# First version of a fused layernorm, 16-head causal attention and gated feed-forward block, written for five engines with hand-placed semaphores

A Trainium2 kernel in raw Bass, reviewed for correctness before it was run.

## The reference

~~~python
import numpy as np
import jax
import jax.numpy as jnp
def _softmax(x, axis=-1):
    return jax.nn.softmax(x, axis=axis)
def _gelu(x):
    return jax.nn.gelu(x, approximate=True)
def _silu(x):
    return jax.nn.silu(x)
def _sigmoid(x):
    return jax.nn.sigmoid(x)
def _layernorm(x, axis=-1, eps=1e-05):
    m = jnp.mean(x, axis=axis, keepdims=True)
    v = jnp.var(x, axis=axis, keepdims=True)
    return (x - m) / jnp.sqrt(v + eps)
def _scatter_add(tgt, idx, src, axis=0):
    return tgt.at[idx].add(src)
def _segment_sum(src, seg, n):
    return jax.ops.segment_sum(src, seg, n)
kernel_name = 'mk_prb_d1_jaxref_r8_ce2649'
def setup_inputs(seed: int=0):
    np.random.seed(seed)
    _w = jnp.asarray
    def _L0_attn_setup():
        import jax, jax.numpy as jnp
        import numpy as np
        N_HEADS = 16
        D_HEAD = 128
        D_MODEL = 256
        MAXLEN = 256
        key = jax.random.key(seed)
        ks = jax.random.split(key, 9)
        b, t = (2, 256)
        hd = N_HEADS * D_HEAD
        init = 0.02
        return {'x': jax.random.normal(ks[0], (b, t, D_MODEL), dtype=jnp.float32), 'Wq': jax.random.normal(ks[1], (D_MODEL, hd), dtype=jnp.float32) * init, 'bq': jnp.zeros((hd,), dtype=jnp.float32), 'Wk': jax.random.normal(ks[2], (D_MODEL, hd), dtype=jnp.float32) * init, 'bk': jnp.zeros((hd,), dtype=jnp.float32), 'Wv': jax.random.normal(ks[3], (D_MODEL, hd), dtype=jnp.float32) * init, 'bv': jnp.zeros((hd,), dtype=jnp.float32), 'Wo': jax.random.normal(ks[4], (hd, D_MODEL), dtype=jnp.float32) * init, 'bo': jnp.zeros((D_MODEL,), dtype=jnp.float32)}
    _L0_attn_in = _L0_attn_setup()
    def _L0_ffn_setup():
        import jax, jax.numpy as jnp
        import numpy as np
        DIM_IN = 256
        DIM_HIDDEN = 1024
        key = jax.random.key(seed)
        k_x, k_g, k_u, k_d = jax.random.split(key, 4)
        s_in = 1.0 / np.sqrt(DIM_IN)
        s_hid = 1.0 / np.sqrt(DIM_HIDDEN)
        x = jax.random.normal(k_x, (4, 256, DIM_IN), dtype=jnp.float32)
        w_gate = jax.random.uniform(k_g, (DIM_HIDDEN, DIM_IN), jnp.float32, -s_in, s_in)
        w_up = jax.random.uniform(k_u, (DIM_HIDDEN, DIM_IN), jnp.float32, -s_in, s_in)
        w_down = jax.random.uniform(k_d, (DIM_IN, DIM_HIDDEN), jnp.float32, -s_hid, s_hid)
        return {'x': x, 'w_gate': w_gate, 'w_up': w_up, 'w_down': w_down}
    _L0_ffn_in = _L0_ffn_setup()
    _d = {'L0_attn_x': _L0_attn_in['x'], 'L0_attn_Wq': _L0_attn_in['Wq'], 'L0_attn_bq': _L0_attn_in['bq'], 'L0_attn_Wk': _L0_attn_in['Wk'], 'L0_attn_bk': _L0_attn_in['bk'], 'L0_attn_Wv': _L0_attn_in['Wv'], 'L0_attn_bv': _L0_attn_in['bv'], 'L0_attn_Wo': _L0_attn_in['Wo'], 'L0_attn_bo': _L0_attn_in['bo'], 'L0_ffn_w_gate': _L0_ffn_in['w_gate'], 'L0_ffn_w_up': _L0_ffn_in['w_up'], 'L0_ffn_w_down': _L0_ffn_in['w_down']}
    _x0 = _d['L0_attn_x']
    _d['L0_attn_x'] = jax.random.normal(jax.random.fold_in(jax.random.key(seed), 1), (4, 1024, 256), dtype=_x0.dtype)
    del _x0
    return _d
def reference(L0_attn_x, L0_attn_Wq, L0_attn_bq, L0_attn_Wk, L0_attn_bk, L0_attn_Wv, L0_attn_bv, L0_attn_Wo, L0_attn_bo, L0_ffn_w_gate, L0_ffn_w_up, L0_ffn_w_down):
    def _L0_attn_ref(x, Wq, bq, Wk, bk, Wv, bv, Wo, bo):
        import jax, jax.numpy as jnp
        import numpy as np
        N_HEADS = 16
        D_HEAD = 128
        D_MODEL = 256
        MAXLEN = 256
        b, t, _ = x.shape
        h, dh = (N_HEADS, D_HEAD)
        scale = 1.0 / np.sqrt(dh).astype(np.float32)
        q = (x @ Wq + bq).reshape(b, h, t, dh)
        k = (x @ Wk + bk).reshape(b, t, h, dh).transpose(0, 2, 3, 1)
        v = (x @ Wv + bv).reshape(b, t, h, dh).transpose(0, 2, 1, 3)
        logits = jnp.einsum('bhtd,bhds->bhts', q, k) * scale
        mask = jnp.triu(jnp.full((t, t), -jnp.inf, dtype=x.dtype), k=1)
        weights = jax.nn.softmax(logits + mask, axis=-1)
        out = jnp.einsum('bhts,bhsd->bhtd', weights, v)
        out = out.transpose(0, 2, 1, 3).reshape(b, t, h * dh)
        return out @ Wo + bo
    def _L0_ffn_ref(x, w_gate, w_up, w_down):
        import jax, jax.numpy as jnp
        import numpy as np
        DIM_IN = 256
        DIM_HIDDEN = 1024
        gate = jnp.einsum('bsd,hd->bsh', x, w_gate)
        up = jnp.einsum('bsd,hd->bsh', x, w_up)
        gated = jax.nn.silu(gate) * up
        return jnp.einsum('bsh,dh->bsd', gated, w_down)
    x = L0_attn_x
    xn = _layernorm(x, axis=-1)
    x = x + _L0_attn_ref(xn, L0_attn_Wq, L0_attn_bq, L0_attn_Wk, L0_attn_bk, L0_attn_Wv, L0_attn_bv, L0_attn_Wo, L0_attn_bo) + _L0_ffn_ref(xn, L0_ffn_w_gate, L0_ffn_w_up, L0_ffn_w_down)
    return x
_drawn_inputs = setup_inputs
def setup_inputs(seed=0):
    import zlib
    import numpy as np
    out = dict(_drawn_inputs(seed))
    spreads = {'L0_attn_bq': (0.0, 0.8),
     'L0_attn_bk': (0.0, 0.8),
     'L0_attn_bv': (0.0, 0.1),
     'L0_attn_bo': (0.0, 0.1)}
    factors = {'L0_attn_Wq': 8.0, 'L0_attn_Wk': 8.0}
    for name, (base, spread) in spreads.items():
        noise = np.random.default_rng([zlib.crc32(name.encode()), seed]).standard_normal(out[name].shape)
        drawn = base * np.exp(spread * noise) if base else spread * noise
        out[name] = jnp.asarray(drawn.astype(out[name].dtype))
    for name, factor in factors.items():
        out[name] = (out[name] * factor).astype(out[name].dtype)
    return out
~~~

## The kernel

A first version; none has passed the check yet.

The kernel computes `x + attention(layernorm(x)) + ffn(layernorm(x))` in two phases that reuse the same SBUF. Phase A normalises, transposes and runs the feed-forward part, leaving `x + bo + ffn` and the transposed activations in DRAM. Phase B runs 64 batch-heads of eight query tiles as a software pipeline with fixed lags, and projections and weight splits fill the gaps according to `plan_pieces` and `plan_splits`. Matmul operands are split into high and low float32r halves and three products are summed, so the result stays near fp32.

~~~python
from contextlib import ExitStack
import numpy as np
import concourse.bass as bass
from concourse import mybir
F32 = mybir.dt.float32
F32R = mybir.dt.float32r
BF16 = mybir.dt.bfloat16
ALU = mybir.AluOpType
ACT = mybir.ActivationFunctionType
AX_X = mybir.AxisListType.X
P = 128
B, T, D = 4, 1024, 256
NH, DH = 16, 128
HD = NH * DH
HID = 1024
KT = D // P
BANK = 512
EPS = 1e-5
SCALE = float(np.float32(1.0) / np.sqrt(np.float32(DH)))
MASKED = -1e30
CH = 512
NC = B * T // CH
CT = CH // P
NT = B * T // P
HT = HID // P
NHD = B * NH
NI = T // P
NG = NHD * NI
NK = NI // 2
QC = 2 * P
GROUP = 4
QTOK = T // NH
RQ = T // QTOK
T_LAG = 2
PV_LAG = 4
Y_LAG = 6
LAST = NG + Y_LAG
HILO = ((0, 0), (0, 1), (1, 0))
T_BANKS = [sum((j + 4) // 4 for j in range(i + 1)) for i in range(NI)]
def t_banks_through(g):
    return T_BANKS[-1] * (g // NI) + T_BANKS[g % NI] if g >= 0 else 0
def plan_pieces():
    before = [("Q", 0, m) for m in range(8)] + [("K", 0, 0), ("K", 0, 1)] + [("V", 0, m) for m in range(4)]
    early, late = {}, {}
    for n in range(NHD):
        r, pair, quad = n % 4, n // 2, n // 4
        e = {i: [] for i in range(NI)}
        l = {i: [] for i in range(NI)}
        batch_end = n % NH == NH - 1
        if n + 1 < NHD:
            at = {0: (1, 3), 1: (0, 2), 2: (1, 3), 3: (0, 1)}[r]
            e[at[0]].append(("K", n + 1, 0))
            e[at[1]].append(("K", n + 1, 1))
        if r == 1 and pair + 1 < NHD // 2:
            for m, i in enumerate((1, 3, 4, 5)):
                e[i].append(("V", pair + 1, m))
        if r == 2 and n % NH != NH - 2 and pair + 1 < NHD // 2:
            for m, (d, i) in enumerate(((e, 5), (e, 6), (e, 7), (l, 7))):
                d[i].append(("V", pair + 1, m))
        if r == 3 and quad + 1 < NHD // GROUP:
            for m in range(8):
                (e if m % 2 == 0 else l)[2 + m // 2].append(("Q", quad + 1, m))
        if batch_end and n + 1 < NHD:
            for m, (d, i) in enumerate(((l, 6), (e, 7), (l, 7), (l, 7))):
                d[i].append(("V", pair + 1, m))
        for i in range(NI):
            early[n * NI + i] = e[i]
            late[n * NI + i] = l[i]
    for pair in range(NHD // 2):
        for k in range(NK):
            g = (2 * pair + 1) * NI + 2 * k + Y_LAG
            early.setdefault(g, []).insert(0, ("y", pair, k))
    order = list(before)
    for g in range(LAST + 1):
        order += early.get(g, []) + late.get(g, [])
    number = {piece: j for j, piece in enumerate(order)}
    return before, early, late, order, number
def plan_splits():
    before = [("Wk", 0), ("Wv", 0), ("Wk", 1)]
    at = {}
    for n in range(NHD):
        r = n % 4
        if n + 2 < NHD:
            at.setdefault((n, 1), []).append(("Wk", n + 2))
        if r == 0:
            at.setdefault((n, 2), []).append(("Wv", n // 2 + 1))
        if r == 1 and n // 2 + 2 < NHD // 2:
            at.setdefault((n, 6), []).append(("Wv", n // 2 + 2))
        if r % 2 == 0:
            at.setdefault((n, 6), []).append(("Wo", n // 2))
    order = list(before)
    for key in sorted(at):
        order += at[key]
    return before, at, {s: j for j, s in enumerate(order)}
def attention_ffn_block(nc, x, Wq, bq, Wk, bk, Wv, bv, Wo, bo, w_gate, w_up, w_down, out):
    before, early, late, pieces, piece_no = plan_pieces()
    splits_before, splits_at, split_no = plan_splits()
    hi_count, c = {}, 0
    for piece in pieces:
        c += piece[0] in "KV"
        hi_count[piece] = c
    xnT_dram = nc.dram_tensor("xnT_dram", [B, 2, P, KT, T], F32, kind="Internal").ap()
    base_dram = nc.dram_tensor("base_dram", [B * T, D], F32, kind="Internal").ap()
    x_rows = x.rearrange("b t d -> (b t) d").rearrange("(n p) d -> p n d", p=P)
    base_rows = base_dram.rearrange("(n p) d -> p n d", p=P)
    out_rows = out.rearrange("b t d -> (b t) d").rearrange("(n p) d -> p n d", p=P)
    Wq_rows = Wq.rearrange("(k p) n -> p k n", p=P)
    Wk_rows = Wk.rearrange("(k p) n -> p k n", p=P)
    Wv_rows = Wv.rearrange("(k p) n -> p k n", p=P)
    Wo_rows = Wo.rearrange("(h p) n -> p h n", p=P)
    ctx = ExitStack()
    with ctx:
        def sb(name, shape, dt, where=ctx):
            return where.enter_context(nc.sbuf_tensor(name, shape, dt))
        def sb2(name, shape, where=ctx):
            return [sb(f"{name}_{part}", shape, F32R, where) for part in ("hi", "lo")]
        def sem(name):
            return ctx.enter_context(nc.semaphore(name))
        ident = sb("ident", [P, P], F32)
        ident_bf = sb("ident_bf", [P, P], BF16)
        mask_bf = sb("mask_bf", [P, P], BF16)
        bias_rows = sb("bias_rows", [3 * NH, P], F32)
        bias = sb("bias", [P, 3 * NH], F32)
        bqs_sb = sb("bqs_sb", [P, RQ], F32)
        bq_sb, bk_sb, bv_sb = (bias[:, j * NH:(j + 1) * NH] for j in range(3))
        a = ExitStack()
        raw_w = sb("raw_w", [P, 3 * KT * HID], F32, a)
        sil = sb("sil", [P, 2, CH], F32, a)
        y_stage = sb("y_stage", [P, 2, 2, D], F32, a)
        wgT = sb2("wgT", [P, KT, HID], a)
        wuT = sb2("wuT", [P, KT, HID], a)
        xnT_a = sb2("xnT_a", [P, 2, KT, CH], a)
        wdT = sb2("wdT", [P, HT, D], a)
        x_sb = sb("x_sb", [P, NT, D], F32, a)
        hid = sb2("hid", [P, 2, HT, CH], a)
        xn_sb = sb("xn_sb", [P, CT, D], F32, a)
        bo_sb = sb("bo_sb", [P, D], F32, a)
        stats = sb("stats", [P, 2, 6], F32, a)
        mean_var = sb("mean_var", [P, NT, 2], F32, a)
        var_eps = sb("var_eps", [P, NT], F32, a)
        std = sb("std", [P, NT], F32, a)
        rstd = sb("rstd", [P, NT], F32, a)
        newton = sb("newton", [P, NT], F32, a)
        a.close()
        wg_raw = raw_w[:, 0:KT * HID].rearrange("p (n d) -> p n d", d=D)
        wu_raw = raw_w[:, KT * HID:2 * KT * HID].rearrange("p (n d) -> p n d", d=D)
        wd_raw = raw_w[:, 2 * KT * HID:3 * KT * HID].rearrange("p (n h) -> p n h", h=HID)
        wq_raw = raw_w[:, 0:KT * HD].rearrange("p (k n) -> p k n", k=KT)
        v = sb2("v", [P, 2, NI, 2 * DH])
        wq = sb2("wq", [P, KT, HD])
        xnT = sb2("xnT", [P, KT, T])
        qT = sb("qT", [P, GROUP, T], F32)
        q = sb2("q", [P, 2, BANK])
        k = sb2("k", [P, 2, T])
        prob = sb("prob", [P, 3, T], F32)
        pT = [sb2("pT_even", [P, NI - 2, QC]), sb2("pT_odd", [P, NI, QC])]
        oT_even = sb2("oT_even", [P, T])
        oT_odd = sb2("oT_odd", [P, 2, QC])
        y = sb("y", [P, NI, D], F32)
        wk_raw = sb("wk_raw", [P, 2, KT, DH], F32)
        wk = sb2("wk", [P, 2, KT, DH])
        wv_raw = sb("wv_raw", [P, KT, 2 * DH], F32)
        wv = sb2("wv", [P, KT, 2 * DH])
        wo_raw = sb("wo_raw", [P, 2, D], F32)
        wo = sb2("wo", [P, 2, D])
        neg_max = sb("neg_max", [P, 4], F32)
        row_sum = sb("row_sum", [P, 4], F32)
        inv_sum = sb("inv_sum", [P, 4], F32)
        def pb(name, cols):
            return ctx.enter_context(nc.psum_tensor(name, [P, cols], F32))
        s_ps = [pb("s_ps0", 2 * BANK), pb("s_ps1", 2 * BANK)]
        t_ps = [pb("t_ps0", BANK), pb("t_ps1", BANK)]
        o_ps = pb("o_ps", BANK)
        m_ps = pb("m_ps", BANK)
        s_x = [sem(f"s_x{n}") for n in range(NC)]
        s_wg, s_wu, s_wd, s_wqraw = sem("s_wg"), sem("s_wu"), sem("s_wd"), sem("s_wqraw")
        s_bias, s_bo = sem("s_bias"), sem("s_bo")
        s_xst = [sem("s_xst0"), sem("s_xst1")]
        s_yst = [sem("s_yst0"), sem("s_yst1")]
        s_xload = [sem("s_xload_hi"), sem("s_xload_lo")]
        s_wkraw = [sem("s_wkraw0"), sem("s_wkraw1")]
        s_wvraw, s_woraw = sem("s_wvraw"), sem("s_woraw")
        s_base = [sem(f"s_base{j}") for j in range(NK)]
        s_out = [sem(f"s_out{j}") for j in range(NK)]
        s_const, s_biasT, s_bcol, s_bqs = sem("s_const"), sem("s_biasT"), sem("s_bcol"), sem("s_bqs")
        s_stat = sem("s_stat")
        s_veps = sem("s_veps")
        s_std = sem("s_std")
        s_xn = sem("s_xn")
        s_ta = sem("s_ta")
        s_tahi = sem("s_tahi")
        s_talo = sem("s_talo")
        s_gate, s_up = sem("s_gate"), sem("s_up")
        s_silu, s_h = sem("s_silu"), sem("s_h")
        s_hidhi, s_hid = sem("s_hidhi"), sem("s_hid")
        s_xbo = sem("s_xbo")
        s_down = sem("s_down")
        s_ffn = sem("s_ffn")
        s_wqhi, s_wq = sem("s_wqhi"), sem("s_wq")
        s_qk = sem("s_qk")
        s_max = sem("s_max")
        s_exp = sem("s_exp")
        s_inv = sem("s_inv")
        s_norm = sem("s_norm")
        s_t = sem("s_t")
        s_thi, s_tlo = sem("s_thi"), sem("s_tlo")
        s_pv = sem("s_pv")
        s_ohi, s_olo = sem("s_ohi"), sem("s_olo")
        s_fill = sem("s_fill")
        s_fillhi = sem("s_fillhi")
        s_piece = sem("s_piece")
        s_qhi, s_q = sem("s_qhi"), sem("s_q")
        s_splithi, s_split = sem("s_splithi"), sem("s_split")
        def waits(eng):
            seen = {}
            def need(s, count):
                if count > seen.get(id(s), 0):
                    seen[id(s)] = count
                    eng.wait_ge(s, count)
            return need
        a_banks = [("wg", j) for j in range(4)] + [("x", 0, kt) for kt in range(KT)]
        a_banks += [("wu", j) for j in range(4)] + [("wd", j) for j in range(4)]
        a_banks += [("x", c, kt) for c in range(1, NC) for kt in range(KT)]
        a_bank_no = {b: j for j, b in enumerate(a_banks)}
        def a_dst(b, part):
            if b[0] == "x":
                return xnT_a[part][:, b[1] % 2, b[2], :]
            if b[0] == "wd":
                return wdT[part][:, 2 * b[1]:2 * b[1] + 2, :].rearrange("p n d -> p (n d)")
            kt, half = divmod(b[1], 2)
            return (wgT if b[0] == "wg" else wuT)[part][:, kt, half * BANK:(half + 1) * BANK]
        def o_slot(n, kc):
            if n % 2 == 0:
                return ([t[:, kc * QC:(kc + 1) * QC] for t in oT_even], ("y", n // 2 - 1, kc) if n >= 2 else None)
            j = (n // 2) * NK + kc - 2
            return ([t[:, kc % 2, :] for t in oT_odd], ("y", j // NK, j % NK) if j >= 0 else None)
        std_groups = [(0, 1), (1, 2), (2, NC)]
        block = ctx.enter_context(nc.Block())
        @block.sync
        def _(eng):
            need = waits(eng)
            def load_x(c):
                eng.dma_start(x_sb[:, c * CT:(c + 1) * CT, :], x_rows[:, c * CT:(c + 1) * CT, :]).then_inc(s_x[c], 16)
            load_x(0)
            eng.dma_start(wg_raw, w_gate.rearrange("(n p) d -> p n d", p=P)).then_inc(s_wg, 16)
            eng.dma_start(wu_raw, w_up.rearrange("(n p) d -> p n d", p=P)).then_inc(s_wu, 16)
            load_x(1)
            eng.dma_start(wd_raw, w_down.rearrange("(n p) h -> p n h", p=P)).then_inc(s_wd, 16)
            eng.dma_start(bo_sb[:, :], bo.partition_broadcast(P)).then_inc(s_bo, 16)
            for c in range(2, NC):
                load_x(c)
            for j, src in enumerate((bq, bk, bv)):
                eng.dma_start(bias_rows[j * NH:(j + 1) * NH, :], src.rearrange("(h p) -> h p", p=P)).then_inc(s_bias, 16)
            def store_xnT(c):
                need(s_talo, a_bank_no[("x", c, KT - 1)] + 1)
                b, half = divmod(c, T // CH)
                for part in range(2):
                    eng.dma_start(xnT_dram[b, part][:, :, half * CH:(half + 1) * CH],
                                  xnT_a[part][:, c % 2, :, :].bitcast(F32)).then_inc(s_xst[c % 2], 16)
            def store_base(c):
                for d in range(2):
                    need(s_ffn, 2 * c + d + 1)
                    t0 = c * CT + 2 * d
                    eng.dma_start(base_rows[:, t0:t0 + 2, :], y_stage[:, d, :, :]).then_inc(s_yst[d], 16)
            store_xnT(0)
            for c in range(NC):
                if c + 1 < NC:
                    store_xnT(c + 1)
                if c == 0:
                    need(s_ta, a_bank_no[("wd", 3)] + 1)
                    eng.dma_start(wq_raw, Wq_rows).then_inc(s_wqraw, 16)
                if c >= 1:
                    store_base(c - 1)
            def load_xnT(b):
                for part in range(2):
                    eng.dma_start(xnT[part][:, :, :].bitcast(F32), xnT_dram[b, part]).then_inc(s_xload[part], 16)
            need(s_up, NC * HT)
            for slot in range(2):
                need(s_xst[slot], 32 * (NC // 2))
            load_xnT(0)
            store_base(NC - 1)
            need(s_down, 2 * NC)
            need(s_ffn, 2 * NC)
            def load_wk(n):
                h = n % NH
                if n >= 2:
                    need(s_split, split_no[("Wk", n - 2)] + 1)
                eng.dma_start(wk_raw[:, n % 2, :, :], Wk_rows[:, :, h * DH:(h + 1) * DH]).then_inc(s_wkraw[n % 2], 16)
            def load_wv(pair):
                h = 2 * pair % NH
                if pair >= 1:
                    need(s_split, split_no[("Wv", pair - 1)] + 1)
                eng.dma_start(wv_raw[:, :, :], Wv_rows[:, :, h * DH:(h + 2) * DH]).then_inc(s_wvraw, 16)
            def load_wo(pair):
                h = 2 * pair % NH
                if pair >= 1:
                    need(s_split, split_no[("Wo", pair - 1)] + 1)
                eng.dma_start(wo_raw[:, :, :], Wo_rows[:, h:h + 2, :]).then_inc(s_woraw, 16)
            def load_base(b, j):
                if b >= 1:
                    need(s_out[j], 16 * b)
                t0 = b * NI + 2 * j
                eng.dma_start(y[:, 2 * j:2 * j + 2, :], base_rows[:, t0:t0 + 2, :]).then_inc(s_base[j], 16)
            def store_out(b, j):
                need(s_piece, piece_no[("y", (b + 1) * NH // 2 - 1, j)] + 1)
                t0 = b * NI + 2 * j
                eng.dma_start(out_rows[:, t0:t0 + 2, :], y[:, 2 * j:2 * j + 2, :]).then_inc(s_out[j], 16)
            load_wk(0)
            load_wv(0)
            load_wk(1)
            load_wo(0)
            for slot in range(2):
                need(s_yst[slot], 16 * NC)
            for j in range(NK):
                load_base(0, j)
            for n in range(NHD):
                r, b = n % 4, n // NH
                if n % NH == 0 and n:
                    for j in range(NK):
                        store_out(b - 1, j)
                        load_base(b, j)
                if n + 2 < NHD:
                    load_wk(n + 2)
                if r == 0:
                    load_wv(n // 2 + 1)
                if r == 1 and n // 2 + 2 < NHD // 2:
                    load_wv(n // 2 + 2)
                if r % 2 == 0 and n:
                    load_wo(n // 2)
                if n % NH == NH - 2 and b + 1 < B:
                    need(s_fill, piece_no[("K", n + 1, 1)] + 1)
                    load_xnT(b + 1)
            for j in range(NK):
                store_out(B - 1, j)
            for j in range(NK):
                need(s_out[j], 16 * B)
        @block.gpsimd
        def _(eng):
            need = waits(eng)
            eng.memset(ident[:, :], 0.0).then_inc(s_const, 1)
            eng.memset(mask_bf[:, :], 0.0).then_inc(s_const, 1)
            need(s_const, 2)
            eng.affine_select(out=ident[:, :], in_=ident[:, :], compare_op=ALU.not_equal, fill=1.0,
                              base=0, pattern=[[-1, P]], channel_multiplier=1).then_inc(s_const, 1)
            eng.affine_select(out=mask_bf[:, :], in_=mask_bf[:, :], compare_op=ALU.is_ge, fill=MASKED,
                              base=0, pattern=[[-1, P]], channel_multiplier=1).then_inc(s_const, 1)
            need(s_const, 4)
            eng.tensor_copy(ident_bf[:, :], ident[:, :]).then_inc(s_const, 1)
            count = {}
            def split(dst, src, sem_hi, sem_lo, index):
                count[id(sem_hi)] = count.get(id(sem_hi), 0) + 1
                eng.tensor_scalar(index(dst[0]), src, 1.0, 1.0, ALU.mult, ALU.mult).then_inc(sem_hi, 1)
                need(sem_hi, count[id(sem_hi)])
                eng.tensor_tensor(index(dst[1]), src, index(dst[0]), ALU.subtract).then_inc(sem_lo, 1)
            for c in range(NC):
                for ht in range(HT):
                    u = c * HT + ht
                    if ht == 0:
                        need(s_xn, c + 1)
                        need(s_bo, 16)
                        for t in range(c * CT, (c + 1) * CT):
                            ins = eng.tensor_tensor(x_sb[:, t, :], x_sb[:, t, :], bo_sb[:, :], ALU.add)
                        ins.then_inc(s_xbo, 1)
                        if c >= 2:
                            need(s_down, 2 * (c - 1))
                    need(s_h, u + 1)
                    split(hid, sil[:, u % 2, :], s_hidhi, s_hid, lambda t: t[:, c % 2, ht, :])
            need(s_wqraw, 16)
            need(s_up, NC * HT)
            for kt in range(KT):
                for half in range(2):
                    cols = slice(half * HD // 2, (half + 1) * HD // 2)
                    split(wq, wq_raw[:, kt, cols], s_wqhi, s_wq, lambda t: t[:, kt, cols])
            need(s_down, 2 * NC)
            need(s_ffn, 2 * NC)
            def split_weight(which):
                what, j = which
                if what == "Wk":
                    need(s_wkraw[j % 2], 16 * (j // 2 + 1))
                    if j >= 2:
                        need(s_fill, piece_no[("K", j - 2, 1)] + 1)
                    split(wk, wk_raw[:, j % 2, :, :], s_splithi, s_split, lambda t: t[:, j % 2, :, :])
                elif what == "Wv":
                    need(s_wvraw, 16 * (j + 1))
                    if j:
                        need(s_fill, piece_no[("V", j - 1, 3)] + 1)
                    split(wv, wv_raw[:, :, :], s_splithi, s_split, lambda t: t[:, :, :])
                else:
                    need(s_woraw, 16 * (j + 1))
                    if j:
                        need(s_fill, piece_no[("y", j - 1, NK - 1)] + 1)
                    split(wo, wo_raw[:, :, :], s_splithi, s_split, lambda t: t[:, :, :])
            def split_q(n, half):
                need(s_piece, piece_no[("Q", n // GROUP, 7)] + 1)
                if n:
                    need(s_qk, NI * (n - 1) + 4 * (half + 1))
                split(q, qT[:, n % GROUP, half * BANK:(half + 1) * BANK], s_qhi, s_q, lambda t: t[:, half, :])
            for which in splits_before:
                split_weight(which)
            split_q(0, 0)
            for g in range(NG + 1):
                if g >= 1:
                    j, L = g - 1, ((g - 1) % NI + 1) * P
                    need(s_inv, j + 1)
                    eng.tensor_scalar(prob[:, j % 3, 0:L], prob[:, j % 3, 0:L], inv_sum[:, j % 4:j % 4 + 1], 1.0,
                                      ALU.mult, ALU.mult).then_inc(s_norm, 1)
                if g == NG:
                    break
                n, i = divmod(g, NI)
                if i == 0:
                    split_q(n, 1)
                for which in splits_at.get((n, i), []):
                    split_weight(which)
                if i == (7 if n % GROUP == GROUP - 1 else 5) and n + 1 < NHD:
                    split_q(n + 1, 0)
        @block.scalar
        def _(eng):
            need = waits(eng)
            def roots(j):
                t0, t1 = std_groups[j][0] * CT, std_groups[j][1] * CT
                need(s_veps, j + 1)
                eng.activation(std[:, t0:t1], var_eps[:, t0:t1], ACT.Sqrt).then_inc(s_std, 1)
            def part_hi(b):
                j = a_bank_no[b]
                need(s_ta, j + 1)
                if b[0] == "x" and b[1] >= 2:
                    need(s_up, (b[1] - 1) * HT)
                    need(s_xst[b[1] % 2], 32 * (b[1] // 2))
                eng.activation(a_dst(b, 0), t_ps[j % 2][:, :], ACT.Copy).then_inc(s_tahi, 1)
            roots(0)
            for b in a_banks[:10]:
                part_hi(b)
            for c in range(NC):
                for ht in range(HT):
                    u = c * HT + ht
                    need(s_gate, u + 1)
                    if u >= 2:
                        need(s_hid, u - 1)
                    eng.activation(sil[:, u % 2, :], s_ps[u % 2][:, 0:CH], ACT.Silu).then_inc(s_silu, 1)
                    if ht == 1 and c + 1 < len(std_groups):
                        roots(c + 1)
                    if ht == 3:
                        if c == 0:
                            for b in a_banks[10:14]:
                                part_hi(b)
                        if c + 1 < NC:
                            for kt in range(KT):
                                part_hi(("x", c + 1, kt))
            need(s_biasT, 1)
            eng.activation(bias[:, :], t_ps[0][:, 0:3 * NH], ACT.Copy).then_inc(s_bcol, 1)
            need(s_bcol, 1)
            eng.activation(bqs_sb[:, :], bq_sb, ACT.Copy, scale=SCALE).then_inc(s_bqs, 1)
            need(s_bqs, 1)
            need(s_ffn, 2 * NC)
            need(s_hid, NC * HT)
            for slot in range(2):
                need(s_yst[slot], 16 * NC)
            def piece_out(piece):
                what, j, m = piece
                if what == "y":
                    return
                need(s_fill, piece_no[piece] + 1)
                if what == "K":
                    if j >= 2:
                        need(s_qk, NI * (j - 1))
                    h = j % NH
                    eng.activation(k[0][:, j % 2, m * BANK:(m + 1) * BANK], m_ps[:, :], ACT.Identity,
                                   bias=bk_sb[:, h:h + 1]).then_inc(s_fillhi, 1)
                elif what == "V":
                    need(s_wq, 4)
                    if j >= 2:
                        need(s_pv, NK * 2 * (j - 1))
                    eng.activation(v[0][:, j % 2, 2 * m:2 * m + 2, :].rearrange("p n d -> p (n d)"), m_ps[:, :],
                                   ACT.Copy).then_inc(s_fillhi, 1)
                else:
                    if j:
                        need(s_q, 2 * GROUP * j)
                    for c2 in range(2):
                        c = 2 * m + c2
                        dst = qT[:, :, :].rearrange("p h (r c) -> p c h r", c=RQ)[:, c]
                        src = m_ps[:, c2 * QC:(c2 + 1) * QC].rearrange("p (h r) -> p h r", h=GROUP)
                        ins = eng.activation(dst, src, ACT.Identity, bias=bqs_sb[:, c:c + 1], scale=SCALE)
                    ins.then_inc(s_piece, 1)
            for piece in before:
                piece_out(piece)
            for g in range(LAST + 1):
                if g < NG:
                    L = (g % NI + 1) * P
                    need(s_max, g + 1)
                    if g >= 3:
                        need(s_t, t_banks_through(g - 3))
                    eng.activation(prob[:, g % 3, 0:L], s_ps[g % 2][:, 0:L], ACT.Exp,
                                   bias=neg_max[:, g % 4:g % 4 + 1],
                                   accum_out=row_sum[:, g % 4:g % 4 + 1]).then_inc(s_exp, 1)
                for piece in early.get(g, []):
                    piece_out(piece)
                j = g - T_LAG
                if 0 <= j < NG:
                    n, i = divmod(j, NI)
                    kc = i // 2
                    ck = n * NK + kc
                    if ck >= 2:
                        need(s_pv, ck - 1)
                    for bank in range((i + 4) // 4):
                        tb = t_banks_through(j - 1) + bank
                        k0, k1 = 4 * bank, min(4 * bank + 4, i + 1)
                        need(s_t, tb + 1)
                        eng.activation(pT[kc % 2][0][:, k0:k1, (i % 2) * P:(i % 2 + 1) * P],
                                       t_ps[tb % 2][:, 0:(k1 - k0) * P].rearrange("p (n t) -> p n t", t=P),
                                       ACT.Copy).then_inc(s_thi, 1)
                j = g - PV_LAG
                if 0 <= j < NG and j % 2 == 1:
                    n, kc = j // NI, (j % NI) // 2
                    ck = n * NK + kc
                    need(s_pv, ck + 1)
                    dst, last_read = o_slot(n, kc)
                    if last_read:
                        need(s_fill, piece_no[last_read] + 1)
                    h = n % NH
                    eng.activation(dst[0], o_ps[:, 0:QC], ACT.Identity, bias=bv_sb[:, h:h + 1]).then_inc(s_ohi, 1)
                for piece in late.get(g, []):
                    piece_out(piece)
        @block.vector
        def _(eng):
            need = waits(eng)
            chain = [0]
            def link(ins):
                chain[0] += 1
                ins.then_inc(s_stat, 1)
                need(s_stat, chain[0])
            def statistics(c):
                need(s_x[c], 16)
                for t in range(c * CT, (c + 1) * CT):
                    link(eng.bn_stats(stats[:, t % 2, :], x_sb[:, t, :]))
                    link(eng.bn_aggr(mean_var[:, t, :], stats[:, t % 2, :]))
            def plus_eps(j):
                t0, t1 = std_groups[j][0] * CT, std_groups[j][1] * CT
                eng.tensor_scalar(var_eps[:, t0:t1], mean_var[:, t0:t1, 1], EPS, None, ALU.add).then_inc(s_veps, 1)
            def inverse_std(j):
                t0, t1 = std_groups[j][0] * CT, std_groups[j][1] * CT
                r, w, s = rstd[:, t0:t1], newton[:, t0:t1], var_eps[:, t0:t1]
                need(s_veps, j + 1)
                need(s_std, j + 1)
                link(eng.reciprocal(r, std[:, t0:t1]))
                link(eng.tensor_tensor(w, r, r, ALU.mult))
                link(eng.tensor_tensor(w, w, s, ALU.mult))
                link(eng.tensor_scalar(w, w, -0.5, 1.5, ALU.mult, ALU.add))
                link(eng.tensor_tensor(r, r, w, ALU.mult))
            def normed(c):
                if c:
                    need(s_ta, a_bank_no[("x", c - 1, KT - 1)] + 1)
                for j in range(CT):
                    t = c * CT + j
                    ins = eng.tensor_scalar(xn_sb[:, j, :], x_sb[:, t, :], mean_var[:, t, 0:1], rstd[:, t:t + 1],
                                            ALU.subtract, ALU.mult)
                ins.then_inc(s_xn, 1)
            def part_lo(b):
                j = a_bank_no[b]
                need(s_tahi, j + 1)
                eng.tensor_tensor(a_dst(b, 1), t_ps[j % 2][:, :], a_dst(b, 0), ALU.subtract).then_inc(s_talo, 1)
            def base_out(c):
                need(s_xbo, c + 1)
                for d in range(2):
                    need(s_down, 2 * c + d + 1)
                    if c:
                        need(s_yst[d], 16 * c)
                    t0 = c * CT + 2 * d
                    eng.tensor_tensor(y_stage[:, d, :, :].rearrange("p n d -> p (n d)"), (o_ps, m_ps)[d][:, :],
                                      x_sb[:, t0:t0 + 2, :].rearrange("p n d -> p (n d)"), ALU.add).then_inc(s_ffn, 1)
            statistics(0)
            plus_eps(0)
            inverse_std(0)
            normed(0)
            for b in a_banks[:10]:
                part_lo(b)
            for c in range(NC):
                for ht in range(HT):
                    u = c * HT + ht
                    if c == 0 and ht == 1:
                        statistics(1)
                        plus_eps(1)
                    if c == 0 and ht >= 3:
                        statistics(ht - 1)
                    if c == 1 and ht == 0:
                        statistics(NC - 1)
                        plus_eps(2)
                    need(s_up, u + 1)
                    need(s_silu, u + 1)
                    eng.tensor_tensor(sil[:, u % 2, :], sil[:, u % 2, :], s_ps[u % 2][:, CH:2 * CH], ALU.mult)\
                       .then_inc(s_h, 1)
                    if ht == 1 and c + 1 < len(std_groups):
                        inverse_std(c + 1)
                    if ht == 2 and c + 1 < NC:
                        normed(c + 1)
                    if ht == 3:
                        if c == 0:
                            for b in a_banks[10:14]:
                                part_lo(b)
                        if c + 1 < NC:
                            for kt in range(KT):
                                part_lo(("x", c + 1, kt))
                if c >= 1:
                    base_out(c - 1)
            base_out(NC - 1)
            need(s_bcol, 1)
            need(s_hid, NC * HT)
            for slot in range(2):
                need(s_yst[slot], 16 * NC)
            def piece_out(piece):
                what, j, m = piece
                if what == "Q":
                    return
                if what == "y":
                    b, pair = divmod(j, NH // 2)
                    need(s_fill, piece_no[piece] + 1)
                    need(s_base[m], 16 * (b + 1))
                    if pair:
                        need(s_piece, piece_no[("y", j - 1, m)] + 1)
                    rows = y[:, 2 * m:2 * m + 2, :].rearrange("p n d -> p (n d)")
                    eng.tensor_tensor(rows, m_ps[:, :], rows, ALU.add).then_inc(s_piece, 1)
                    return
                need(s_fillhi, hi_count[piece])
                if what == "K":
                    h, cols = j % NH, slice(m * BANK, (m + 1) * BANK)
                    eng.scalar_tensor_tensor(out=k[1][:, j % 2, cols], in0=m_ps[:, :], scalar=bk_sb[:, h:h + 1],
                                             in1=k[0][:, j % 2, cols], op0=ALU.add, op1=ALU.subtract)\
                       .then_inc(s_piece, 1)
                else:
                    hi, lo = (t[:, j % 2, 2 * m:2 * m + 2, :].rearrange("p n d -> p (n d)") for t in v)
                    eng.tensor_tensor(lo, m_ps[:, :], hi, ALU.subtract).then_inc(s_piece, 1)
            for piece in before:
                piece_out(piece)
            for g in range(LAST + 1):
                if g < NG:
                    need(s_qk, g + 1)
                    if g >= 4:
                        need(s_exp, g - 3)
                    L = (g % NI + 1) * P
                    eng.tensor_reduce(neg_max[:, g % 4:g % 4 + 1], s_ps[g % 2][:, 0:L], AX_X, ALU.max,
                                      negate=True).then_inc(s_max, 1)
                if 1 <= g <= NG:
                    j = g - 1
                    need(s_exp, j + 1)
                    if j >= 4:
                        need(s_norm, j - 3)
                    eng.reciprocal(inv_sum[:, j % 4:j % 4 + 1], row_sum[:, j % 4:j % 4 + 1]).then_inc(s_inv, 1)
                for piece in early.get(g, []):
                    piece_out(piece)
                j = g - T_LAG
                if 0 <= j < NG:
                    n, i = divmod(j, NI)
                    kc = i // 2
                    for bank in range((i + 4) // 4):
                        tb = t_banks_through(j - 1) + bank
                        k0, k1 = 4 * bank, min(4 * bank + 4, i + 1)
                        need(s_thi, tb + 1)
                        hi, lo = (t[:, k0:k1, (i % 2) * P:(i % 2 + 1) * P] for t in pT[kc % 2])
                        eng.tensor_tensor(lo, t_ps[tb % 2][:, 0:(k1 - k0) * P].rearrange("p (n t) -> p n t", t=P), hi,
                                          ALU.subtract).then_inc(s_tlo, 1)
                j = g - PV_LAG
                if 0 <= j < NG and j % 2 == 1:
                    n, kc = j // NI, (j % NI) // 2
                    need(s_ohi, n * NK + kc + 1)
                    dst, _ = o_slot(n, kc)
                    h = n % NH
                    eng.scalar_tensor_tensor(out=dst[1], in0=o_ps[:, 0:QC], scalar=bv_sb[:, h:h + 1], in1=dst[0],
                                             op0=ALU.add, op1=ALU.subtract).then_inc(s_olo, 1)
                for piece in late.get(g, []):
                    piece_out(piece)
        @block.tensor
        def _(eng):
            need = waits(eng)
            def product(dst, terms):
                for j, (sta, mov) in enumerate(terms):
                    for s, m in HILO:
                        ins = eng.matmul(dst, sta[s], mov[m], start=(j == 0 and (s, m) == HILO[0]),
                                         stop=(j == len(terms) - 1 and (s, m) == HILO[-1]))
                return ins
            def parts(t, index):
                return [index(t[0]), index(t[1])]
            def transposes(b):
                j = a_bank_no[b]
                need(s_const, 3)
                if b[0] == "x":
                    need(s_xn, b[1] + 1)
                    src = [xn_sb[:, t, b[2] * P:(b[2] + 1) * P] for t in range(CT)]
                elif b[0] == "wd":
                    need(s_wd, 16)
                    src = [wd_raw[:, dt, ht * P:(ht + 1) * P] for ht in (2 * b[1], 2 * b[1] + 1) for dt in range(KT)]
                else:
                    need(s_wg if b[0] == "wg" else s_wu, 16)
                    kt, half = divmod(b[1], 2)
                    raw = wg_raw if b[0] == "wg" else wu_raw
                    src = [raw[:, 4 * half + ht, kt * P:(kt + 1) * P] for ht in range(4)]
                if j >= 2:
                    need(s_talo, j - 1)
                for c, s in enumerate(src):
                    ins = eng.transpose(t_ps[j % 2][:, c * P:(c + 1) * P], s, ident[:, :])
                ins.then_inc(s_ta, 1)
            def gate_up(c, ht):
                u = c * HT + ht
                need(s_talo, a_bank_no[("x", c, KT - 1)] + 1)
                if u == 0:
                    need(s_talo, a_bank_no[("wu", 3)] + 1)
                if u >= 2:
                    need(s_h, u - 1)
                for w, half, done in ((wgT, 0, s_gate), (wuT, 1, s_up)):
                    terms = [(parts(w, lambda t: t[:, kt, ht * P:(ht + 1) * P]),
                              parts(xnT_a, lambda t: t[:, c % 2, kt, :])) for kt in range(KT)]
                    product(s_ps[u % 2][:, half * CH:(half + 1) * CH], terms).then_inc(done, 1)
            def down(c):
                need(s_talo, a_bank_no[("wd", 3)] + 1)
                need(s_hid, (c + 1) * HT)
                for d in range(2):
                    if c:
                        need(s_ffn, 2 * (c - 1) + d + 1)
                    for t2 in range(2):
                        t = 2 * d + t2
                        terms = [(parts(hid, lambda h: h[:, c % 2, ht, t * P:(t + 1) * P]),
                                  parts(wdT, lambda w: w[:, ht, :])) for ht in range(HT)]
                        ins = product((o_ps, m_ps)[d][:, t2 * D:(t2 + 1) * D], terms)
                    ins.then_inc(s_down, 1)
            for b in a_banks[:10]:
                transposes(b)
            for c in range(NC):
                for ht in range(HT):
                    gate_up(c, ht)
                    if ht == 3:
                        if c == 0:
                            for b in a_banks[10:14]:
                                transposes(b)
                        if c + 1 < NC:
                            for kt in range(KT):
                                transposes(("x", c + 1, kt))
                if c >= 1:
                    down(c - 1)
            down(NC - 1)
            need(s_bias, 48)
            need(s_talo, len(a_banks))
            eng.transpose(t_ps[0][:, 0:3 * NH], bias_rows[:, :], ident[0:3 * NH, 0:3 * NH]).then_inc(s_biasT, 1)
            need(s_ffn, 2 * NC)
            need(s_const, 5)
            def issue_piece(piece):
                what, j, m = piece
                need(s_piece, piece_no[piece])
                if what == "y":
                    need(s_split, split_no[("Wo", j)] + 1)
                    need(s_olo, NK * (2 * j + 1) + m + 1)
                    for t2 in range(2):
                        even = parts(oT_even, lambda t: t[:, (2 * m + t2) * P:(2 * m + t2 + 1) * P])
                        odd = parts(oT_odd, lambda t: t[:, m % 2, t2 * P:(t2 + 1) * P])
                        terms = [(o, parts(wo, lambda t: t[:, hh, :])) for hh, o in enumerate((even, odd))]
                        ins = product(m_ps[:, t2 * D:(t2 + 1) * D], terms)
                    ins.then_inc(s_fill, 1)
                    return
                heads_per = {"K": 1, "V": 2, "Q": GROUP}[what]
                for part in range(2):
                    need(s_xload[part], 16 * (j * heads_per // NH + 1))
                if what == "K":
                    need(s_split, split_no[("Wk", j)] + 1)
                    terms = [(parts(wk, lambda t: t[:, j % 2, kt, :]),
                              parts(xnT, lambda t: t[:, kt, m * BANK:(m + 1) * BANK])) for kt in range(KT)]
                    ins = product(m_ps[:, :], terms)
                elif what == "V":
                    need(s_split, split_no[("Wv", j)] + 1)
                    for t2 in range(2):
                        st = 2 * m + t2
                        terms = [(parts(xnT, lambda t: t[:, kt, st * P:(st + 1) * P]),
                                  parts(wv, lambda t: t[:, kt, :])) for kt in range(KT)]
                        ins = product(m_ps[:, t2 * 2 * DH:(t2 + 1) * 2 * DH], terms)
                else:
                    need(s_wq, 4)
                    tok = j * GROUP % NH * QTOK
                    for c2 in range(2):
                        c = 2 * m + c2
                        terms = [(parts(wq, lambda t: t[:, kt, c * P:(c + 1) * P]),
                                  parts(xnT, lambda t: t[:, kt, tok:tok + QC])) for kt in range(KT)]
                        ins = product(m_ps[:, c2 * QC:(c2 + 1) * QC], terms)
                ins.then_inc(s_fill, 1)
            def scores(g):
                n, i = divmod(g, NI)
                need(s_piece, piece_no[("K", n, 1)] + 1)
                need(s_q, 2 * n + i // 4 + 1)
                if g >= 2:
                    need(s_exp, g - 1)
                L = (i + 1) * P
                qi = parts(q, lambda t: t[:, i // 4, (i % 4) * P:(i % 4 + 1) * P])
                for c0 in range(0, L, BANK):
                    c1 = min(c0 + BANK, L)
                    ki = parts(k, lambda t: t[:, n % 2, c0:c1])
                    for s, m in HILO:
                        ins = eng.matmul(s_ps[g % 2][:, c0:c1], qi[s], ki[m], start=(s, m) == HILO[0],
                                         stop=(c1 < L and (s, m) == HILO[-1]))
                eng.matmul(s_ps[g % 2][:, L - P:L], ident_bf[:, :], mask_bf[:, :], start=False, stop=True)\
                   .then_inc(s_qk, 1)
            def transpose_weights(g):
                i = g % NI
                need(s_norm, g + 1)
                for bank in range((i + 4) // 4):
                    tb = t_banks_through(g - 1) + bank
                    if tb == 0:
                        need(s_bcol, 1)
                    if tb >= 2:
                        need(s_tlo, tb - 1)
                    for kt in range(4 * bank, min(4 * bank + 4, i + 1)):
                        ins = eng.transpose(t_ps[tb % 2][:, (kt % 4) * P:(kt % 4 + 1) * P],
                                            prob[:, g % 3, kt * P:(kt + 1) * P], ident[:, :])
                    ins.then_inc(s_t, 1)
            def weights_times_v(n, kc, second):
                ck = n * NK + kc
                need(s_tlo, t_banks_through(n * NI + 2 * kc + 1))
                need(s_piece, piece_no[("V", n // 2, 3)] + 1)
                need(s_olo, ck)
                last = 2 * kc + 1
                for kt in range(kc + 1, last + 1) if second else range(kc + 1):
                    c0 = P if kt == last else 0
                    vi = parts(v, lambda t: t[:, n // 2 % 2, kt, (n % 2) * DH:(n % 2 + 1) * DH])
                    pi = parts(pT[kc % 2], lambda t: t[:, kt, c0:QC])
                    for s, m in HILO:
                        ins = eng.matmul(o_ps[:, c0:QC], vi[s], pi[m], start=(kt == 0 and (s, m) == HILO[0]),
                                         stop=(kt == last and (s, m) == HILO[-1]))
                if second:
                    ins.then_inc(s_pv, 1)
            for piece in before:
                issue_piece(piece)
            for g in range(LAST + 1):
                if g < NG:
                    scores(g)
                for piece in early.get(g, []):
                    issue_piece(piece)
                if 0 <= g - T_LAG < NG:
                    transpose_weights(g - T_LAG)
                j = g - PV_LAG
                if 0 <= j < NG:
                    weights_times_v(j // NI, (j % NI) // 2, j % 2 == 1)
                for piece in late.get(g, []):
                    issue_piece(piece)
_INS = ["L0_attn_x", "L0_attn_Wq", "L0_attn_bq", "L0_attn_Wk", "L0_attn_bk", "L0_attn_Wv", "L0_attn_bv",
        "L0_attn_Wo", "L0_attn_bo", "L0_ffn_w_gate", "L0_ffn_w_up", "L0_ffn_w_down"]
def kernel(**inputs):
    import concourse.bacc as bacc
    from concourse.bass_utils import run_bass_kernel_spmd
    nc = bacc.Bacc("TRN2", target_bir_lowering=False, num_devices=1)
    arrays, args = {}, []
    for name in _INS:
        arr = np.ascontiguousarray(inputs[name])
        arrays[f"in_{name}"] = arr
        args.append(nc.dram_tensor(f"in_{name}", arr.shape, mybir.dt.from_np(arr.dtype), kind="ExternalInput").ap())
    out = nc.dram_tensor("out_0", (B, T, D), F32, kind="ExternalOutput").ap()
    attention_ffn_block(nc, *args, out)
    r = run_bass_kernel_spmd(nc, [arrays], core_ids=[0])
    return r.results[0]["out_0"]
~~~

## The check

The check is the build for the chip, then a run in the instruction-level simulator with its race detector on. The run must end, and the outputs must be finite and agree with the reference within bounds. The ways it can end:

A. it passes
B. a data race: two accesses to the same memory (SBUF, PSUM or DRAM) that nothing orders, a PSUM bank conflict among them
C. a semaphore race: a wait that different increments can meet, or an increment or clear that is not ordered with a wait and can change what the wait sees
D. deadlock or hang: instructions wait on each other for ever, whether the build finds the cycle, the simulator stops, or the run times out
E. NaN or inf turns up in an output or on the way
F. wrong values: finite, but they differ from the reference by more than the check allows
G. a read of memory that was never written or still holds another tile's data, or an access out of bounds
H. the build refuses the kernel: no space, an operand or instruction that the hardware rules do not allow, or a check of the builder such as low-precision accumulation
I. the chip stops the program with an error

## The review, before the run

**Space.** Phase A takes about 202,544 bytes per partition, phase B about 202,800, and the persistent tensors about 1.8 KB. All fit under 208 KiB. PSUM is 2+2+1+1+1+1 = 8 banks. There are about 72 semaphores.

**Overlay of the two phases.**
- `v` hi lies on `wq_raw`; the scalar engine waits `need(s_wq, 4)`.
- `v` lo lies on `wd_raw`, `sil` and `y_stage`; vector waits on `s_hid` and `s_yst`.
- `wq` lies on `wgT`/`wuT`; gpsimd waits `need(s_up, NC * HT)`.
- `xnT` lies on `xnT_a`; sync waits on `s_up` and both `s_xst`.
- `qT`, `q`, `k`, `prob`, `pT`, `oT`, `y` and the weight buffers come after `s_ffn` or `s_down`. Safe.

**Phase A.** The 28 `a_banks` run in the same order on PE, scalar and vector. `need(s_talo, j - 1)` frees `t_ps[j % 2]`. `hid` is freed by `need(s_down, 2 * (c - 1))` and `sil` by `need(s_hid, u - 1)`. Counts match.

**PSUM.** Successive groups in a bank never interleave. By the Trainium skill's PSUM page, `start` clears bits and not data, so packed halves survive. The mask matmul lands on columns whose bits are set. `o_ps` is held by `need(s_olo, ck)`.

**Shared counter.** `s_piece` is raised by scalar and vector. PE waits `need(s_piece, piece_no[piece])` before each piece, so the increments are ordered.

**Layout and numerics.** The untransposed q reshape (64 tokens per head, t = 16r + c) matches the `qT` rearrange. The mask keeps j <= p. Adding `bv` after normalised weights is valid. `pT_even` needs only six key tiles.

**Ring slots.** `prob` (3), `neg_max`/`row_sum`/`inv_sum` (4), `pT` (2) and `oT_odd` (2) all have sufficient waits.

**Least trusted: the sync queue at a batch boundary.** At n = 16 sync first runs, for j = 0..3, `store_out(b - 1, j)` and `load_base(b, j)`. Only afterwards does it reach `load_wk(n + 2)`, which is `load_wk(18)`.

`store_out(0, 3)` waits for piece `("y", 7, 3)`. `plan_pieces` places it at g = (2·7+1)·8 + 2·3 + 6 = 132.

`plan_splits` puts `("Wk", 18)` at (16, 1), which is gpsimd step g = 129. There `need(s_wkraw[j % 2], 16 * (j // 2 + 1))` asks for 160. Loads 0, 2, …, 16 give only 144. The missing 16 can come only from `load_wk(18)`.

While gpsimd stands at step 129 it has normalised tile 128. Tile 129 is normalised at the top of step 130. PE at g = 131 runs `transpose_weights(129)`, which waits `need(s_norm, 130)`, so PE never reaches the early pieces of g = 132.

The loop is closed:
- gpsimd waits for the `wk_raw` load;
- sync waits for `y(7, 3)`;
- that piece waits for PE to pass g = 131;
- PE waits for gpsimd's normalisation of tile 129.

No other path loads Wk 18, and the first three stores do not help because j = 3 is the blocker. The same pattern stands at n = 32 and 48. Other dependencies around the boundary are met: `load_xnT(1)` follows K(15, 1) at g = 115, Wv 8 is split at (13, 6), and `split_q(16, 0)` is at (15, 7).

**Other doubts.** `xnT` is written by DMA through `bitcast(F32)` and read as float32r, which a builder rule on producers could refuse. In `scores` and `weights_times_v` the closing `stop` covers only some of the group's columns. Neither is as concrete as the cycle.

Chances: A 3%, B 3%, C 2%, D 82%, E 1%, F 2%, G 1%, H 5%, I 1%.

Forecast: D

## The result

The version deadlocked.

~~~text
DeadlockException: Deadlock detected!
simulate(): machine quiescent with 48 timeline(s) still parked — deadlock:
  core 0 I-1315: parked on SemWait { wait: SyncWait { sync_type: semaphore, id: 120, ant_name: Some("s_wkraw0"), wait_mode: sem_ge_imm, wait_value: Some(160), wait_reg: None }, receive_overhead_ns: 8 }
  core 0 I-19480: parked on DeviceAcquire { device: Engine { engine: PE, component: WAIT_STAGE }, role: OTHER, parts: DeviceParts { mask: 65535, mode: 0 } }
  core 0 I-19480: parked on SemWait { wait: SyncWait { sync_type: semaphore, id: 158, ant_name: Some("s_norm"), wait_mode: sem_ge_imm, wait_value: Some(130), wait_reg: None }, receive_overhead_ns: 29 }
  core 0 I-19481: parked on DeviceAcquire { device: Engine { engine: PE, component: WAIT_STAGE }, role: OTHER, parts: DeviceParts { mask: 65535, mode: 0 } }
  core 0 I-19482: parked on DeviceAcquire { device: Engine { engine: PE, component: WAIT_STAGE }, role: OTHER, parts: DeviceParts { mask: 65535, mode: 0 } }
  core 0 I-19483: parked on DeviceAcquire { device: Engine { engine: PE, component: WAIT_STAGE }, role: OTHER, parts: DeviceParts { mask: 65535, mode: 0 } }
  core 0 I-19484: parked on DeviceAcquire { device: Engine { engine: PE, component: WAIT_STAGE }, role: OTHER, parts: DeviceParts { mask: 65535, mode: 0 } }
  core 0 I-19485: parked on DeviceAcquire { device: Engine { engine: PE, component: WAIT_STAGE }, role: OTHER, parts: DeviceParts { mask: 65535, mode: 0 } }
  core 0 I-19486: parked on DeviceAcquire { device: Engine { engine: PE, component: WAIT_STAGE }, role: OTHER, parts: DeviceParts { mask: 65535, mode: 0 } }
  core 0 I-19487: parked on DeviceAcquire { device: Engine { engine: PE, component: WAIT_STAGE }, role: OTHER, parts: DeviceParts { mask: 65535, mode: 0 } }
  core 0 I-212: parked on SemWait { wait: SyncWait { sync_type: semaphore, id: 167, ant_name: Some("s_piece"), wait_mode: sem_ge
~~~

## The repair

A later version passed the same check. Against the failing version:

~~~diff
--- before.py
+++ after.py
@@ -315,10 +315,6 @@
                 load_base(0, j)
             for n in range(NHD):
                 r, b = n % 4, n // NH
-                if n % NH == 0 and n:
-                    for j in range(NK):
-                        store_out(b - 1, j)
-                        load_base(b, j)
                 if n + 2 < NHD:
                     load_wk(n + 2)
                 if r == 0:
@@ -327,6 +323,10 @@
                     load_wv(n // 2 + 2)
                 if r % 2 == 0 and n:
                     load_wo(n // 2)
+                if n % NH == 0 and n:
+                    for j in range(NK):
+                        store_out(b - 1, j)
+                        load_base(b, j)
                 if n % NH == NH - 2 and b + 1 < B:
                     need(s_fill, piece_no[("K", n + 1, 1)] + 1)
                     load_xnT(b + 1)
~~~

## Which parts matter

Each of these was run through the same check:

- only the part of the repair at lines 318 to 321 (from `if n % NH == 0 and n:`) of the failing version: deadlocked, as before
- only the part of the repair at lines 330 to 330 (from `if n % NH == NH - 2 and b + 1 < B:`) of the failing version: deadlocked, as before

## Why

**The lines.** In the sync queue's loop over `n`, the block `if n % NH == 0 and n:` with `store_out(b - 1, j)` and `load_base(b, j)` stands ahead of `load_wk(n + 2)`. The queue runs in order, so at trip n = 16 the load of Wk 18 cannot be issued until all four stores have passed their waits.

**Code order of each party at the first batch boundary.**
- Sync, trip n = 16: `store_out(0, 0..3)`, each followed by `load_base(1, j)`, and only then `load_wk(18)`.
- Gpsimd, step g = 129: it normalises tile 128, which brings `s_norm` to 129. Then it runs the splits listed at (16, 1), the first of which is `("Wk", 18)`. Tile 129 is normalised at the top of step 130.
- PE: `transpose_weights(129)` in step 131, then the early pieces of step 132, where `plan_pieces` puts `("y", 7, 3)`: 15·8 + 6 + 6 = 132.

**The waits.**
- Gpsimd needs `s_wkraw[0]` at 16·(18//2 + 1) = 160. The even loads 0, 2, …, 16 are nine and give 144. This is the printed wait on `s_wkraw0` for 160.
- PE needs `s_norm` at 130 and has 129. This is the printed wait on `s_norm` for 130.
- Sync needs `s_piece` past y(7, 3). Vector can raise it only after PE has issued that piece. The printed `s_piece` wait of I-212 fits this, though its value is cut off.

Pieces y(7, 0) to y(7, 2) fall at g = 126, 128 and 130, which PE reaches, so j = 3 closes the ring. The slot of `wk_raw` was already free: `load_wk(18)` asks only for the split of Wk 16, listed at (14, 1). Queue position alone held the load back.

**The repair.** It moves the block behind `load_wk`, `load_wv` and `load_wo`. At n = 16 those loads wait only for splits of Wk 16 (14, 1), Wv 8 (13, 6) and Wo 7 (14, 6), all before step 129. Gpsimd then gets Wk 18, reaches step 130 and raises `s_norm` to 130. PE passes g = 131 and issues y(7, 3), and the stores proceed. The dependency ring is gone, so this is a cure and not a silenced check.

**The parts.** Each half alone deadlocked, so the deletion and the insertion are one move.
- With the insertion alone, the old block still stands ahead of `load_wk`, and the same ring remains.
- With the deletion alone, no `load_base` runs for batches 1 to 3. By the code, vector's `need(s_base[m], 16 * (b + 1))` asks for 32 in batch 1, and `s_base[m]` then stays at 16. That would be a different deadlock. The messages of these two runs are not printed, so this reading rests on the code.

No line of the repair is idle.

**Not settled.** Most of the 48 parked timelines are cut off or are PE entries on `WAIT_STAGE`. By the same count, moving only `load_wk` ahead of the block would break this ring, since step 130 normalises tile 129 before it waits for Wv 9 (not run). The boundaries at n = 32 and 48 have the same shape, but the failing run never got there.

## On a chip

It would hang a chip too: the ring is made of ordinary semaphore waits and in-order instruction streams in the code, not of a simulator rule. The Trainium skill's page "Debugging Trainium Hangs" names an unsatisfiable set of semaphore waits as a cause of kernel hangs, ending in a timeout. No chip run is shown.

## The review in hindsight

The review was right, and the tool's two legible values, 160 on `s_wkraw0` and 130 on `s_norm`, are the ones it had worked out. The deciding step was to read the sync queue as one ordered list at the batch boundary: `store_out(b - 1, j)` comes before `load_wk(n + 2)`. The review then put the step of y(7, 3), g = 132, beside the step where gpsimd needs Wk 18, g = 129.

It also named j = 3 as the store that blocks, without giving the steps of the other three, and it stated that no other path loads Wk 18.

One gap is small. It did not say that the buffer for Wk 18 was already free, because the split of Wk 16 stands at (14, 1). That fact shows the order of the queue to be the only obstacle, and it points straight at the repair.

Its side doubts, the `bitcast(F32)` load and the partial `stop`, did not stop the build or the run of the repaired version.

## What to carry to other kernels

When one queue issues both the loads that feed a pipeline and the stores that drain it, list its instructions in order. For each blocking wait, compare the pipeline step that satisfies it with the step that needs the next load behind it. If the load is needed first, and the draining step cannot be reached until that need is met, the program deadlocks even if every buffer is free. Do this at batch boundaries in particular, where a lagged last result falls in the next batch's steps.
